# A change to a kernel

A Trainium2 kernel in raw Bass for eight cores. Each change is traced through the code before it is run; then its result is given, and at the end why.

## The inputs

From the reference program:

~~~python
kernel_name = 'mk_macaron_d1_jaxref_r8_aea259'
_drawn_inputs = setup_inputs
def setup_inputs(seed: int=0):
    np.random.seed(seed)
    _w = jnp.asarray
    def _L0_attn_setup():
        import jax, jax.numpy as jnp
        import numpy as np
        NUM_HEADS = 16
        key = jax.random.key(seed)
        ks = jax.random.split(key, 11)
        B, S, D = (4, 128, 128)
        M = 128
        hd = D // NUM_HEADS
        s = 0.02
        return {'x': jax.random.normal(ks[0], (B, S, D), jnp.float32), 'Wq': jax.random.normal(ks[1], (D, D), jnp.float32) * s, 'bq': jax.random.normal(ks[2], (D,), jnp.float32) * s, 'Wk': jax.random.normal(ks[3], (D, D), jnp.float32) * s, 'bk': jax.random.normal(ks[4], (D,), jnp.float32) * s, 'Wv': jax.random.normal(ks[5], (D, D), jnp.float32) * s, 'bv': jax.random.normal(ks[6], (D,), jnp.float32) * s, 'Wo': jax.random.normal(ks[7], (D, D), jnp.float32) * s, 'bo': jax.random.normal(ks[8], (D,), jnp.float32) * s, 'rel_k': jax.random.normal(ks[9], (2 * M + 1, hd), jnp.float32), 'rel_v': jax.random.normal(ks[10], (2 * M + 1, hd), jnp.float32)}
    _L0_attn_in = _L0_attn_setup()
    def _L0_ffn_setup():
        import jax, jax.numpy as jnp
        import numpy as np
        HIDDEN = 128
        INTER = 512
        key = jax.random.key(seed)
        k1, k2, k3, k4, k5 = jax.random.split(key, 5)
        hidden_states = jax.random.normal(k1, (4, 256, HIDDEN), dtype=jnp.float32)
        W1 = jax.random.normal(k2, (HIDDEN, INTER), dtype=jnp.float32) * (1.0 / np.sqrt(HIDDEN))
        b1 = jax.random.normal(k3, (INTER,), dtype=jnp.float32) * 0.02
        W2 = jax.random.normal(k4, (INTER, HIDDEN), dtype=jnp.float32) * (1.0 / np.sqrt(INTER))
        b2 = jax.random.normal(k5, (HIDDEN,), dtype=jnp.float32) * 0.02
        return {'hidden_states': hidden_states, 'W1': W1, 'b1': b1, 'W2': W2, 'b2': b2}
    _L0_ffn_in = _L0_ffn_setup()
    _d = {'L0_attn_x': _L0_attn_in['x'], 'L0_attn_Wq': _L0_attn_in['Wq'], 'L0_attn_bq': _L0_attn_in['bq'], 'L0_attn_Wk': _L0_attn_in['Wk'], 'L0_attn_bk': _L0_attn_in['bk'], 'L0_attn_Wv': _L0_attn_in['Wv'], 'L0_attn_bv': _L0_attn_in['bv'], 'L0_attn_Wo': _L0_attn_in['Wo'], 'L0_attn_bo': _L0_attn_in['bo'], 'L0_attn_rel_k': _L0_attn_in['rel_k'], 'L0_attn_rel_v': _L0_attn_in['rel_v'], 'L0_ffn_W1': _L0_ffn_in['W1'], 'L0_ffn_b1': _L0_ffn_in['b1'], 'L0_ffn_W2': _L0_ffn_in['W2'], 'L0_ffn_b2': _L0_ffn_in['b2']}
    _x0 = _d['L0_attn_x']
    _d['L0_attn_x'] = jax.random.normal(jax.random.fold_in(jax.random.key(seed), 1), (8, 512, 128), dtype=_x0.dtype)
    del _x0
    return _d
def setup_inputs(seed=0):
    import zlib
    import numpy as np
    out = dict(_drawn_inputs(seed))
    spreads = {}
    factors = {'L0_attn_Wq': 6.465,
     'L0_attn_bq': 8.0,
     'L0_attn_Wk': 8.0,
     'L0_attn_bk': 8.0,
     'L0_attn_Wv': 7.096,
     'L0_attn_bv': 8.0,
     'L0_attn_bo': 3.181,
     'L0_attn_rel_k': 5.117,
     'L0_ffn_b1': 5.104,
     'L0_ffn_b2': 3.433}
    for name, (base, spread) in spreads.items():
        noise = np.random.default_rng([zlib.crc32(name.encode()), seed]).standard_normal(out[name].shape)
        drawn = base * np.exp(spread * noise) if base else spread * noise
        out[name] = jnp.asarray(drawn.astype(out[name].dtype))
    for name, factor in factors.items():
        out[name] = (out[name] * factor).astype(out[name].dtype)
    return out
~~~

## The kernel

This version passes the check below. Parts that the changes do not touch are left out, as marked.

~~~python
from contextlib import ExitStack
import numpy as np
import concourse.bass as bass
from concourse import mybir
F32 = mybir.dt.float32
BF16 = mybir.dt.bfloat16
ALU = mybir.AluOpType
ACT = mybir.ActivationFunctionType
AX = mybir.AxisListType.X
CORES = 8
P = 128
S, D = 512, 128
H, HD = 16, 8
INTER = 512
REL = 128
NC = S // P
UQ = 32
UPG = P // UQ
UNITS = S // UQ
COLS = H * UQ
HALF_S = S // 2
EPS = 1e-5
SCALE = float(HD) ** -0.5
PAIRS = [(0, 0), (0, 1), (0, 2), (1, 0), (1, 1), (1, 2), (2, 0), (2, 1)]
PARTS = 3
NP = len(PAIRS)
Q_ROWS = [slice(0, 3), slice(3, 6), slice(6, 8)]
HALF = NP * HD
TR0, TRW = 512, 1024
NEARW = 2 * REL + 1
TV0 = 2 * P - 1
TVW = 3 * P
QUAD = 4
TILES = P // (QUAD * HD)
ROWQ = QUAD * TILES
SUM_ROW = 3 * HD
W_BUFS = 3
WARM_NORM, WARM_SPLIT, WARM_END = (7, 3), 4, 2
def seat(h):
    return (h // 3, h % 3, 0) if h < 12 else (h - 12, 0, 1)
BY_QUADRANT = sorted(range(H), key=lambda h: (seat(h)[2], seat(h)[1], seat(h)[0]))
def small_constants():
# ... lines 43 to 55 left out
    for place in range(3):
        sel[p, p // HALF, place, HD * place + p % HD] = 1
    return np.ascontiguousarray(np.concatenate(
        [ident, part, own.reshape(P, -1), gather.reshape(P, -1), sel.reshape(P, -1)], axis=1))
def stack_constants():
    p, r = np.arange(P)[:, None], np.arange(P)[None, :]
    head, hp, pair = p % 32 // HD, r // HALF, np.array(PAIRS)[r % NP]
    same_d = p % HD == (r % HALF) // NP
    mats = [same_d & (head == 2 * al + hp) & (pair[:, :, 1] == i) for al in range(2) for i in range(PARTS)]
    mats += [same_d & (head == beta) & (pair[:, :, 0] == i) for beta in range(4) for i in range(PARTS)]
    one = np.where(np.concatenate(mats, axis=1), 0x3F80, 0).astype(np.uint16)
    return np.ascontiguousarray(one).view(np.float32)
CW = small_constants().shape[1]
C_PART, C_OWN = P, P + PARTS
C_GATHER = C_OWN + 2 * QUAD
C_SEL = C_GATHER + 2 * (P + H)
SEL_K, SEL_R, SEL_N = 0, 6, 18
def build(nc, x, wqT, wkT, wvT, woT, bq, bk, bv, bo, relk_rows, relv_ext, w1, b1, w2, b2, cst, stk, out):
    with ExitStack() as ctx:
        def sb(name, shape, dt=F32):
            return ctx.enter_context(nc.sbuf_tensor(name, shape, dt))
        def ps(name, shape):
            return ctx.enter_context(nc.psum_tensor(name, shape, F32))
        def sem(name):
            return ctx.enter_context(nc.semaphore(name))
        stack_q = nc.dram_tensor("stack_q", (3, H, HD, NP, S), BF16).ap()
        w1_sb = sb("w1_sb", [P, INTER])
        w2_sb = sb("w2_sb", [P, NC, D])
        wq_sb, wk_sb, wv_sb, wo_sb = (sb(n, [P, D]) for n in ("wq_sb", "wk_sb", "wv_sb", "wo_sb"))
        b1_sb = sb("b1_sb", [P, NC])
# ... lines 86 to 105 left out
        xn3T = sb("xn3T", [P, P])
        h3T = [sb(f"h3T{i}", [P, NC, P]) for i in range(2)]
        x2 = [sb(f"x2_{i}", [P, D]) for i in range(NC)]
        out_sb = [sb(f"out_sb{i}", [P, D]) for i in range(NC)]
        k2 = sb("k2", [P, H // 2, S], BF16)
        qh = sb("qh", [P, 2, H, P], BF16)
# ... lines 112 to 125 left out
        def room(buf, sizes):
            flat, at = w[buf][:].rearrange("p c h q -> p (c h q)"), np.cumsum([0] + sizes)
            return [flat[:, int(a):int(z)] for a, z in zip(at, at[1:])]
        x_in, xb, relk_f, relk_rest, relk_mix, relk_part, kp, k_rest = room(
            1, [S, S, NEARW, NEARW, NEARW, NEARW, PARTS * S // 2, S])
        x_in, xb = (t.rearrange("p (c d) -> p c d", c=NC) for t in (x_in, xb))
        relk_part = relk_part.bitcast(BF16)[:, 0:NEARW]
        stk_f, qp, qe, qo, q_rest = room(2, [SEL_N * P // 2] + 3 * [PARTS * S // 2] + [S])
        stk_bf = stk_f.bitcast(BF16).rearrange("p (n r) -> p n r", n=SEL_N)
        kp, qp, qe, qo = (t.bitcast(BF16).rearrange("p (i s) -> p i s", i=PARTS) for t in (kp, qp, qe, qo))
        ps_s = ps("ps_s", [P, NC * COLS])
        ps_x = ps("ps_x", [P, 4 * 512])
        ps_m = ps_x[:, 0:512]
        ps_r = ps_x[:, 512:1024]
        def ps_o(G):
            return ps_x[:, 1024:1536] if G < NC - 1 else ps_s[:, 3 * COLS:4 * COLS]
        def post(G, i, n=P):
            if G == NC - 1:
                bank = (ps_s[:, 2 * COLS:3 * COLS], ps_s[:, 0:COLS], ps_s[:, COLS:2 * COLS], ps_m)[i]
                return bank[:, 0:n]
            return ps_x[:, 1536 + P * i:1536 + P * i + n]
        x_loaded, cst_loaded, up_loaded, down_loaded = sem("x_loaded"), sem("cst_loaded"), sem("up_loaded"), sem("down_loaded")
        qkv_loaded, stk_loaded, relk_loaded = sem("qkv_loaded"), sem("stk_loaded"), sem("relk_loaded")
        late_loaded, tv_loaded = sem("late_loaded"), sem("tv_loaded")
        zeros_set, halves_set, zeroed, qeo_zeroed = sem("zeros_set"), sem("halves_set"), sem("zeroed"), sem("qeo_zeroed")
        ones_set, seats_set = sem("ones_set"), sem("seats_set")
        stats, var_made, rstds, xn_made = sem("stats"), sem("var_made"), sem("rstds"), sem("xn_made")
        transposed, xnT_made = sem("transposed"), sem("xnT_made")
        up_done, relu_done, down_done = sem("up_done"), sem("relu_done"), sem("down_done")
        half_made, xb_made, x1_made, x1_biased = sem("half_made"), sem("xb_made"), sem("x1_made"), sem("x1_biased")
        q_done, k_done, later_q_done, v_done = sem("q_done"), sem("k_done"), sem("later_q_done"), sem("v_done")
        k_part, q_part = [[sem(f"{n}_part{i}") for i in range(PARTS)] for n in "kq"]
        k_left, q_left, later_q, later_q_left = sem("k_left"), sem("q_left"), sem("later_q"), sem("later_q_left")
        q_low, even_odd = sem("q_low"), [sem("even_odd1"), sem("even_odd2")]
        tr_step = sem("tr_step")
        bias_row_done, bias_row_made, bias_summed = sem("bias_row_done"), sem("bias_row_made"), sem("bias_summed")
        q_stacked, k_stacked = sem("q_stacked"), sem("k_stacked")
        q_cast_act, q_cast_dve, k_cast_act, k_cast_dve = sem("q_cast_act"), sem("q_cast_dve"), sem("k_cast_act"), sem("k_cast_dve")
        v_laid = [sem("v_pad_laid"), sem("v_far_laid")]
        q_stored = sem("q_stored")
        q_ready = [sem(f"q_ready{g}") for g in range(NC)]
        scored, evacuated = sem("scored"), sem("evacuated")
        mtmp_made, maxed, max_known = sem("mtmp_made"), sem("maxed"), sem("max_known")
        max_turned, top_made, max_copied = sem("max_turned"), sem("top_made"), sem("max_copied")
        shifted, exped = sem("shifted"), sem("exped")
        rel_done = sem("rel_done")
        masked, w_read, o_done, o_copied = sem("masked"), sem("w_read"), sem("o_done"), sem("o_copied")
        compacted, rden_made, att_made = sem("compacted"), sem("rden_made"), sem("att_made")
        att_turned, attT_made = sem("att_turned"), sem("attT_made")
        projected, x2_transposed = sem("projected"), sem("x2_transposed")
        x2_up_done, x2_down_done = sem("x2_up_done"), sem("x2_down_done")
        x2_made, x2_stats, x2_rstd, xn3_made = sem("x2_made"), sem("x2_stats"), sem("x2_rstd"), sem("xn3_made")
        x2_var, x2_biased = sem("x2_var"), sem("x2_biased")
        xn3T_made, h3_made, h3_last, fin_made = sem("xn3T_made"), sem("h3_made"), sem("h3_last"), sem("fin_made")
        out_stored = sem("out_stored")
        x_t = x.rearrange("(t p) d -> p t d", p=P)
        out_t = out.rearrange("(t p) d -> t p d", p=P)
        cst_loads = [(cst_sb[:, 0:C_GATHER], cst[:, 0:C_GATHER])]
        up_loads = [(w1_sb[:], w1), (b1_sb[:], b1)]
        relk_loads = [(relk_f, relk_rows)]
        down_loads = [(w2_sb[:], w2.rearrange("(c p) d -> p c d", p=P)), (b2_sb[:], b2)]
        qkv_loads = [(wk_sb[:], wkT), (wq_sb[:], wqT), (bk_sb[:], bk), (bq_sb[:], bq), (wv_sb[:], wvT), (bv_sb[:], bv)]
        late_loads = [(cst_sb[:, C_GATHER:CW], cst[:, C_GATHER:CW]), (bo_sb[:], bo), (wo_sb[:], woT)]
        tv_loads = [(tv[:], bass.AP(relv_ext.tensor, 0, [[HD, P], [1, TVW * HD]]))]
        N_LATE = len(late_loads) + NC
        def at_least(e, s, n):
            if n > 0:
                e.wait_ge(s, n)
        def lay_values(n):
            src, dst = ps_o(0).rearrange("p (c h d) -> p c h d", c=NC, d=HD), (v_pad, v_far)[n]
            for place in range(4):
                lo, hi, step = (place, 12, 3) if place < 3 else (12, H, 1)
                c0 = HD * (place % 3)
                yield dst[:, :, lo:hi:step, c0:c0 + HD], src[:, :, lo:hi:step, :]
        LAST_HALVES = [slice(NC // 2, NC), slice(0, NC // 2)]
        CHUNK_HALVES = [((0, 1), (2, 3))] * (NC - 1) + [((2, 3), (0, 1))]
        LATER = [slice(P, 2 * P), slice(2 * P, S)]
        N_STORED = 16 * 3 * PARTS
        def cast_queries(copy, share, of_heads):
            rows = slice(HALF * share, HALF * share + HALF)
            src = ps_x[rows].rearrange("r (h q) -> r h q", h=H)
            if of_heads:
                return copy(qh[rows, 0].rearrange("r (a hp) q -> r hp a q", hp=2)[:, share],
                            src.rearrange("r (a hp) q -> r hp a q", hp=2)[:, share])
            return copy(qq[rows, 0].rearrange("r h (q two) -> r two h q", two=2)[:, share],
                        src.rearrange("r h (q two) -> r two h q", two=2)[:, share])
        K_SHARE = [4, 6]
        def cast_keys(copy, share, hf):
            pairs = (slice(0, K_SHARE[hf]), slice(K_SHARE[hf], H // 2))[share]
            bank = (ps_s, ps_x)[hf].rearrange("p (a s) -> p a s", s=HALF_S)
            return copy(k2[:, pairs, HALF_S * hf:HALF_S * (hf + 1)], bank[:, pairs])
        def load_queries(sp, g, pause=False):
            q = slice(P * g, P * g + P)
            for hp in range(2):
                rows = slice(HALF * hp, HALF * hp + HALF)
                if pause and hp:
                    sp.wait_ge(scored, NC * (UPG * (g - 1) + 1) + 2)
                sp.dma_start(qh[rows, g % 2].rearrange("r (a hp) q -> r hp a q", hp=2)[:, hp],
                             stack_q[0].rearrange("(a hp) d c s -> hp (d c) a s", hp=2)[hp][:, :, q]
                             ).then_inc(q_ready[g], 16)
                if pause:
                    sp.wait_ge(scored, NC * (UPG * (g - 1) + hp) + NC)
                sp.dma_start(qq[rows, g % 2], stack_q[1 + hp].rearrange("h d c s -> (d c) h s")[:, :, q]
                             ).then_inc(q_ready[g], 16)
        block = ctx.enter_context(nc.Block())
        @block.sync
        def _(sp):
            sp.dma_start(x_in, x_t).then_inc(x_loaded, 16)
            for loads, loaded in ((cst_loads, cst_loaded), (up_loads, up_loaded), (relk_loads, relk_loaded), (down_loads, down_loaded),
                                  ([(stk_f, stk)], stk_loaded), (qkv_loads, qkv_loaded), (tv_loads, tv_loaded), (late_loads, late_loaded)):
                for dst, src in loads:
                    sp.dma_start(dst, src).then_inc(loaded, 16)
            for c in range(NC):
                sp.dma_start(relv_far[:, c, :],
                             bass.AP(relv_ext.tensor, c // 2 * 2 * TV0 * HD, [[0, P], [1, HD]])).then_inc(late_loaded, 16)
            for n, cols in enumerate(LATER):
                for i, pairs in enumerate(Q_ROWS):
                    sp.wait_ge(even_odd[n], 2 * (i + 1))
                    for k, src in enumerate((qp, qe, qo)):
                        sp.dma_start(stack_q[k].rearrange("h d c s -> (h d) c s")[:, pairs, cols],
                                     src[:, i:i + 1, cols].to_broadcast([P, len(range(NP)[pairs]), cols.stop - cols.start])
                                     ).then_inc(q_stored, 16)
                if n == 0:
                    sp.wait_ge(q_stored, N_STORED)
                    load_queries(sp, 1)
            sp.wait_ge(q_stored, 2 * N_STORED)
            for g in range(2, NC):
                sp.wait_ge(scored, NC * UPG * (g - 1))
                load_queries(sp, g, pause=g == NC - 1)
            for G in range(NC):
                sp.wait_ge(fin_made, G + 1)
                sp.dma_start(out_t[G], out_sb[G][:]).then_inc(out_stored, 16)
            sp.wait_ge(out_stored, 16 * NC)
        @block.tensor
        def _(pe):
            def transpose_half(i, hf):
                for m in (2 * hf, 2 * hf + 1):
                    pe.wait_ge(xn_made, NC * i + m + 1)
                    bank = ps_s[:, HALF_S * hf:HALF_S * hf + HALF_S] if i else ps_x[:, 512 * hf:512 * hf + HALF_S]
                    mm = pe.transpose(bank[:, P * (m % 2):P * (m % 2) + P], xn4[i][:, m, :], ident)
                mm.then_inc(transposed, 1)
            def warm(n, bank):
                for _ in range(n):
                    pe.matmul(bank, zeros[:, 0:P], zeros[:], start=True, stop=True)
            def stack_queries(i):
                pe.wait_ge(q_part[i], 1)
                for beta in range(4):
                    for b in range(4):
                        mm = pe.matmul(ps_x[:, 512 * b + P * beta:512 * b + P * beta + P],
                                       stk_bf[32 * b:32 * b + 32, SEL_R + PARTS * beta + i, :], qp[32 * b:32 * b + 32, i, 0:P],
                                       start=(i == 0 and beta == 0), stop=(i == PARTS - 1 and beta == 3), skip_group_check=True)
                if i == PARTS - 1:
                    mm.then_inc(q_stacked, 1)
            def stack_keys(hf):
                for i in range(PARTS):
                    pe.wait_ge(k_part[i], hf + 1)
                    for al in range(2):
                        for b in range(4):
                            mm = pe.matmul((ps_s, ps_x)[hf][:, 512 * b + HALF_S * al:512 * b + HALF_S * (al + 1)],
                                           stk_bf[32 * b:32 * b + 32, SEL_K + PARTS * al + i, :],
                                           kp[32 * b:32 * b + 32, i, HALF_S * hf:HALF_S * (hf + 1)],
                                           start=(i == 0 and al == 0), stop=(i == PARTS - 1 and al == 1), skip_group_check=True)
                mm.then_inc(k_stacked, 1)
            def project_later_queries():
                pe.matmul(ps_r[:, 0:HALF_S], wq_sb[:], xnT[1][:, HALF_S:S], start=True, stop=True).then_inc(later_q_done, 1)
            def project_value_bias():
                pe.wait_ge(late_loaded, 16 * N_LATE)
                pe.matmul(ps_s[:, S:S + P], bv_sb[:].to_broadcast([P, P]), wo_sb[:],
                          start=True, stop=True).then_inc(bias_row_done, 1)
            def project_values():
                for c in range(NC):
                    mm = pe.matmul(ps_o(0)[:, P * c:P * c + P], xnT[1][:, P * c:P * c + P], wv_sb[:], start=True, stop=True)
                mm.then_inc(v_done, 1)
            def scores(t, chunks):
# ... lines 300 to 302 left out
                for c in chunks:
# ... lines 304 to 310 left out
                    if abs(c - g) <= 1:
                        cols = bank.rearrange("p (h q) -> p h q", h=H)
                        for q in range(0, UQ, 2):
                            j0 = P * (c - g) - UQ * j - q + TR0
                            mm = pe.matmul(cols[:, :, q:q + 2], tr[:, j0:j0 + P],
                                           qq[:, g % 2, :, UQ * j + q:UQ * j + q + 2],
                                           start=False, stop=(q == UQ - 2), skip_group_check=True)
                    else:
                        j0 = TRW - P if c > g else 0
                        mm = pe.matmul(bank, tr[:, j0:j0 + P], qq[:, g % 2, :, UQ * j:UQ * j + UQ],
                                       start=False, stop=True, skip_group_check=True)
                    mm.then_inc(scored, 1)
            def turn(u):
                pe.wait_ge(maxed, u + 1)
                at_least(pe, max_copied, u)
                for b in range(UPG):
                    mm = pe.transpose(ps_m[:, P * b:P * b + P], mx[u % 2][:, P * b:P * b + P], ident)
                mm.then_inc(max_turned, 1)
            def spread_max(u):
                pe.wait_ge(top_made, u + 1)
                for b in range(UPG):
                    mm = pe.transpose(ps_m[:, P * b:P * b + P], top[u % 2][:, b:b + 1].to_broadcast([P, P]), ident)
                mm.then_inc(max_known, 1)
            def values(G, chunks):
                first, last = CHUNK_HALVES[G][0][0], CHUNK_HALVES[G][1][-1]
                pe.wait_ge(exped, UPG * (G + 1) + (1 if G == NC - 1 and last in chunks else 0))
                if first in chunks:
                    if G < NC - 1:
                        at_least(pe, o_copied, G)
                    else:
                        pe.wait_ge(evacuated, 2 * UNITS)
                    if G == 0:
                        for laid in v_laid:
                            pe.wait_ge(laid, 4)
                for c in chunks:
                    v = v_far if abs(c - G) > 1 else v_pad
                    for n, h in enumerate(BY_QUADRANT):
                        quad, _, region = seat(h)
# ... lines 349 to 353 left out
            def relative(u):
                G, j = divmod(u, UPG)
                pe.wait_ge(exped, u + 1)
                if u == 0:
                    pe.wait_ge(later_q, 1)
                    pe.wait_ge(tv_loaded, 16)
                    pe.wait_ge(late_loaded, 16 * N_LATE)
                if j == 0:
                    at_least(pe, masked, 2 * G)
                near = [c for c in range(NC) if abs(c - G) <= 1]
                for op in range(UQ // ROWQ * j, UQ // ROWQ * (j + 1)):
                    for c in near:
                        for jj in range(TILES):
                            q0 = ROWQ * op + QUAD * jj
                            i0 = P * (c - G) - q0 + TV0 - (QUAD - 1)
                            mm = pe.matmul(ps_r[32 * jj:32 * jj + 32, H * QUAD * op:H * QUAD * (op + 1)],
                                           tv[:, HD * i0:HD * (i0 + QUAD)], w[G % W_BUFS][:, c, :, q0:q0 + QUAD],
                                           start=(c == near[0]), stop=(c == near[-1]))
                mm.then_inc(rel_done, 1)
            def select(G):
                pe.wait_ge(masked, 2 * (G + 1))
                for n in range(0, H, 4):
                    for pair in range(2):
                        for h in BY_QUADRANT[n:n + 4]:
                            quad, place, region = seat(h)
                            cols = ps_o(G)[32 * quad:32 * quad + 32, P * region:P * region + P]
                            mm = pe.matmul(cols.rearrange("p (o a r) -> p o a r", a=2, r=2 * QUAD)[:, :, pair],
                                           sel[:, pair, place, :], rown[:, h].rearrange("p (o r) -> p o r", r=2 * QUAD),
                                           start=False, stop=(region == 1 and pair == 1), skip_group_check=True)
                mm.then_inc(o_done, 1)
            def compact(G):
                pe.wait_ge(o_copied, G + 1)
                if G < NC - 1:
                    at_least(pe, fin_made, G)
                for region in range(2):
                    mm = pe.matmul(post(G, 0, P + H), o_sb[:, region, :], gather[:, region, :],
                                   start=(region == 0), stop=(region == 1))
                mm.then_inc(compacted, 1)
            def turn_attention(G):
                pe.wait_ge(att_made, G + 1)
                pe.transpose(post(G, 2), att[:], ident).then_inc(att_turned, 1)
            def project(G):
                pe.wait_ge(attT_made, G + 1)
                pe.matmul(post(G, 0), attT[:], wo_sb[:], start=True, stop=True).then_inc(projected, 1)
            def transpose_x2(G):
                pe.wait_ge(xn3_made, G + 1)
                pe.transpose(post(G, 0), xn3[:], ident).then_inc(x2_transposed, 1)
            def up(G):
                pe.wait_ge(xn3T_made, G + 1)
                for i in range(NC):
                    mm = pe.matmul(post(G, i), w1_sb[:, P * i:P * i + P], xn3T[:], start=True, stop=True)
                    if i == NC - 1 or G == NC - 1:
                        mm.then_inc(x2_up_done, 1)
            def down(G):
                if G < NC - 1:
                    pe.wait_ge(h3_made, G + 1)
                for i in range(NC):
                    if G == NC - 1:
                        pe.wait_ge((h3_made, h3_last)[i % 2], (G + 1, 1)[i % 2] + i // 2)
                    mm = pe.matmul(post(G, 0), h3T[G % 2][:, i, :], w2_sb[:, i, :], start=(i == 0), stop=(i == NC - 1))
                mm.then_inc(x2_down_done, 1)
            pe.wait_ge(zeros_set, 1)
            pe.wait_ge(cst_loaded, 16)
            for hf in range(2):
                transpose_half(0, hf)
            pe.wait_ge(up_loaded, 16 * len(up_loads))
            for hf in range(2):
                pe.wait_ge(xnT_made, hf + 1)
                for i in range(NC):
                    mm = pe.matmul(ps_s[:, HALF_S * (NC * hf + i):HALF_S * (NC * hf + i + 1)], w1_sb[:, P * i:P * i + P],
                                   xnT[0][:, HALF_S * hf:HALF_S * (hf + 1)], start=True, stop=True)
                    if i % 2 == 1:
                        mm.then_inc(up_done, 1)
            pe.wait_ge(down_loaded, 16 * len(down_loads))
            for hf in range(2):
                pe.wait_ge(relu_done, hf + 1)
                for m in (2 * hf, 2 * hf + 1):
                    for i in range(NC):
                        mm = pe.matmul(ps_x[:, 512 * (2 + hf) + P * (m % 2):512 * (2 + hf) + P * (m % 2) + P],
                                       hT[:, i, P * m:P * m + P], w2_sb[:, i, :], start=(i == 0), stop=(i == NC - 1))
                mm.then_inc(down_done, 1)
            pe.wait_ge(qkv_loaded, 16 * len(qkv_loads))
            for hf in range(2):
                warm(WARM_NORM[hf], ps_x[:, S * hf:S * hf + S])
                transpose_half(1, hf)
                pe.wait_ge(xnT_made, 2 + hf + 1)
                if hf == 0:
                    pe.matmul(ps_s[:, S:S + HALF_S], wq_sb[:], xnT[1][:, 0:HALF_S], start=True, stop=True).then_inc(q_done, 1)
                pe.matmul(ps_s[:, S * (2 + hf):S * (2 + hf) + HALF_S], wk_sb[:],
                          xnT[1][:, HALF_S * hf:HALF_S * (hf + 1)], start=True, stop=True).then_inc(k_done, 1)
            pe.wait_ge(stk_loaded, 16)
            pe.wait_ge(x1_made, 2)
            for i in range(PARTS):
                stack_queries(i)
            pe.wait_ge(q_left, 1)
            pe.wait_ge(k_left, 2)
            project_value_bias()
            warm(WARM_SPLIT, ps_s[:, 0:S])
            pe.wait_ge(bias_row_made, 1)
            stack_keys(0)
            pe.wait_ge(q_cast_act, 2)
            pe.wait_ge(q_cast_dve, 2)
            stack_keys(1)
            pe.wait_ge(tr_step, TR_STEPS)
            pe.wait_ge(k_cast_act, 1)
            pe.wait_ge(k_cast_dve, 1)
            scores(0, (0, 1))
            pe.wait_ge(k_cast_act, 2)
            pe.wait_ge(k_cast_dve, 2)
            scores(0, (2, 3))
            scores(1, (0, 1))
# ... lines 465 to 527 left out
            turn(11)
            values(1, CHUNK_HALVES[1][0])
            scores(14, (0, 1))
            values(1, CHUNK_HALVES[1][1])
            transpose_x2(0)
            spread_max(11)
            scores(14, (2, 3))
            turn(12)
            up(0)
            select(1)
            spread_max(12)
            down(0)
            scores(15, (0, 1))
            turn(13)
            compact(1)
            relative(8)
            spread_max(13)
            turn_attention(1)
            scores(15, (2, 3))
            turn(14)
            project(1)
            relative(9)
            spread_max(14)
            values(2, CHUNK_HALVES[2][0])
            relative(10)
            turn(15)
            transpose_x2(1)
            relative(11)
            up(1)
            spread_max(15)
            values(2, CHUNK_HALVES[2][1])
            relative(12)
            select(2)
            down(1)
            relative(13)
            compact(2)
            relative(14)
            values(3, CHUNK_HALVES[3][0])
            relative(15)
            values(3, CHUNK_HALVES[3][1])
            turn_attention(2)
            select(3)
            project(2)
            warm(WARM_END, ps_r)
            compact(3)
            warm(2 * WARM_END, ps_r)
            turn_attention(3)
            transpose_x2(2)
            project(3)
            up(2)
            transpose_x2(3)
            up(3)
            down(2)
            down(3)
        @block.scalar
        def _(act):
            def copy_half(i, hf):
                act.wait_ge(transposed, 2 * i + hf + 1)
                bank = ps_s[:, HALF_S * hf:HALF_S * hf + HALF_S] if i else ps_x[:, 512 * hf:512 * hf + HALF_S]
                act.copy(xnT[i][:, HALF_S * hf:HALF_S * (hf + 1)], bank).then_inc(xnT_made, 1)
            def evacuate(t, pair):
                g, j = divmod(t, UPG)
                if j == 0 and pair == 0:
                    at_least(act, w_read, g - W_BUFS + 1)
                    if g == 2:
                        act.wait_ge(q_stored, 2 * N_STORED)
                act.wait_ge(scored, NC * t + 2 * pair + 2)
                dst = w[g % W_BUFS][:, 2 * pair:2 * pair + 2, :, UQ * j:UQ * j + UQ].rearrange("p c h q -> p (c h) q")
                src = ps_s[:, 2 * COLS * pair:2 * COLS * (pair + 1)].rearrange("p (a q) -> p a q", q=UQ)
                act.copy(dst, src).then_inc(evacuated, 1)
            def exponent(u, chunks=slice(0, NC)):
                g, j = divmod(u, UPG)
                second = int(chunks == LAST_HALVES[1])
                act.wait_ge(shifted, u + 1 + second)
                v = w[g % W_BUFS][:, chunks, :, UQ * j:UQ * j + UQ].rearrange("p c h q -> p (c h) q")
                act.activation(v, v, ACT.Exp, scale=SCALE).then_inc(exped, 1)
            def copy_max(u):
                act.wait_ge(max_known, u + 1)
                at_least(act, shifted, u - 1)
                act.copy(mb[u % 2][:], ps_m).then_inc(max_copied, 1)
            def copy_o(G):
                act.wait_ge(o_done, G + 1)
                at_least(act, compacted, G)
                act.copy(o_sb[:].rearrange("p r q -> p (r q)"), ps_o(G)[:, 0:2 * P]).then_inc(o_copied, 1)
            def copy_attention(G):
                act.wait_ge(att_turned, G + 1)
                at_least(act, projected, G)
                act.copy(attT[:], post(G, 2)).then_inc(attT_made, 1)
            def copy_x2(G):
                act.wait_ge(x2_transposed, G + 1)
                act.copy(xn3T[:], post(G, 0)).then_inc(xn3T_made, 1)
            def relu(G):
                act.wait_ge(x2_up_done, G + 1)
                for i in range(NC):
                    ins = act.activation(h3T[G % 2][:, i, :], post(G, i), ACT.Relu, bias=b1_sb[:, i:i + 1])
                ins.then_inc(h3_made, 1)
            def relu_last():
                for i in (0, 2):
                    act.wait_ge(x2_up_done, NC + i)
                    act.activation(h3T[(NC - 1) % 2][:, i, :], post(NC - 1, i), ACT.Relu,
                                   bias=b1_sb[:, i:i + 1]).then_inc(h3_made, 1)
            for hf in range(2):
                copy_half(0, hf)
            for hf in range(2):
                for i in range(NC):
                    act.wait_ge(up_done, 2 * hf + i // 2 + 1)
                    ins = act.activation(hT[:, i, HALF_S * hf:HALF_S * (hf + 1)],
                                         ps_s[:, HALF_S * (NC * hf + i):HALF_S * (NC * hf + i + 1)], ACT.Relu,
                                         bias=b1_sb[:, i:i + 1])
                ins.then_inc(relu_done, 1)
            act.wait_ge(tr_step, 8)
            for n in range(2):
                rows, a, z = slice(HALF * n, HALF * n + HALF), TR0 - REL + n, TR0 + REL + n
                act.copy(tr[rows, 0:a], tr[rows, a:a + 1].to_broadcast([HALF, a])).then_inc(tr_step, 1)
                act.copy(tr[rows, z + 1:TRW], tr[rows, z:z + 1].to_broadcast([HALF, TRW - z - 1])).then_inc(tr_step, 1)
            def upper_queries():
                act.wait_ge(q_done, 1)
                act.activation(qp[:, 0, 0:HALF_S], ps_s[:, S:S + HALF_S], ACT.Identity, bias=bq_sb[:, 0:1]).then_inc(q_part[0], 1)
            def middle_queries():
                act.wait_ge(q_left, 1)
                act.copy(qp[:, 1, 0:HALF_S], q_rest[:, 0:HALF_S]).then_inc(q_part[1], 1)
            def upper_keys(hf):
                act.wait_ge(k_done, hf + 1)
                act.activation(kp[:, 0, HALF_S * hf:HALF_S * (hf + 1)], ps_s[:, S * (2 + hf):S * (2 + hf) + HALF_S],
                               ACT.Identity, bias=bk_sb[:, 0:1]).then_inc(k_part[0], 1)
            def middle_keys(hf):
                cols = slice(HALF_S * hf, HALF_S * (hf + 1))
                act.wait_ge(k_left, hf + 1)
                act.copy(kp[:, 1, cols], k_rest[:, cols]).then_inc(k_part[1], 1)
            def query_cast(of_heads):
                act.wait_ge(q_stacked, 1)
                cast_queries(act.copy, 0, of_heads).then_inc(q_cast_act, 1)
            def key_cast(hf):
                act.wait_ge(k_stacked, hf + 1)
                cast_keys(act.copy, 0, hf).then_inc(k_cast_act, 1)
            def later_queries():
                act.wait_ge(later_q_done, 1)
                act.activation(q_rest[:, HALF_S:S], ps_r[:, 0:HALF_S], ACT.Identity, bias=bq_sb[:, 0:1]).then_inc(later_q, 1)
                act.wait_ge(later_q, 1)
                act.copy(qp[:, 0, HALF_S:S], q_rest[:, HALF_S:S]).then_inc(q_part[0], 1)
            def near_values():
                act.wait_ge(seats_set, 1)
                act.wait_ge(v_done, 1)
                for dst, src in lay_values(0):
                    act.copy(dst, src).then_inc(v_laid[0], 1)
            def later_middle():
                act.wait_ge(later_q_left, 1)
                act.copy(qp[:, 1, HALF_S:S], q_rest[:, HALF_S:S]).then_inc(q_part[1], 1)
# ... lines 676 to 776 left out
        def _(dve):
            def moments(i, src, chunks):
                lo, hi = chunks[0], chunks[-1] + 1
                n0 = 2 * NC * i + 2 * lo
                for m in chunks:
                    dve.bn_stats(st4[:, m, :], src[:, m, :]).then_inc(stats, 1)
                for k, m in enumerate(chunks):
                    dve.wait_ge(stats, n0 + k + 1)
                    dve.bn_aggr(mv4[:, m, :], st4[:, m, :]).then_inc(stats, 1)
                dve.wait_ge(stats, n0 + 2 * len(chunks))
                dve.tensor_scalar(var4[:, lo:hi], mv4[:, lo:hi, 1], EPS, None, ALU.add).then_inc(var_made, 1)
            def normalise(i, src, chunks):
                dve.wait_ge(rstds, 1 if i == 0 else 2 + chunks[0] // 2)
                for m in chunks:
                    dve.tensor_scalar(xn4[i][:, m, :], src[:, m, :], mv4[:, m, 0:1], rstd4[:, m:m + 1],
                                      ALU.subtract, ALU.mult).then_inc(xn_made, 1)
            def first_residual(hf):
                dve.wait_ge(down_done, hf + 1)
                dve.wait_ge(xb_made, 1)
                dve.scalar_tensor_tensor(out=x1[:, 2 * hf:2 * hf + 2, :],
                                         in0=ps_x[:, 512 * (2 + hf):512 * (2 + hf) + HALF_S].rearrange("p (m d) -> p m d", m=2),
                                         scalar=0.5, in1=xb[:, 2 * hf:2 * hf + 2, :],
                                         op0=ALU.mult, op1=ALU.add).then_inc(x1_made, 1)
            def left_queries():
                dve.wait_ge(q_part[0], 1)
                dve.scalar_tensor_tensor(out=q_rest[:, 0:HALF_S], in0=ps_s[:, S:S + HALF_S], scalar=bq_sb[:, 0:1],
                                         in1=qp[:, 0, 0:HALF_S], op0=ALU.add, op1=ALU.subtract).then_inc(q_left, 1)
            def left_keys(hf):
                cols = slice(HALF_S * hf, HALF_S * (hf + 1))
                dve.wait_ge(k_part[0], hf + 1)
                dve.scalar_tensor_tensor(out=k_rest[:, cols], in0=ps_s[:, S * (2 + hf):S * (2 + hf) + HALF_S],
                                         scalar=bk_sb[:, 0:1], in1=kp[:, 0, cols],
                                         op0=ALU.add, op1=ALU.subtract).then_inc(k_left, 1)
            def lower_queries():
                dve.wait_ge(q_part[1], 1)
                dve.tensor_tensor(qp[:, 2, 0:P], q_rest[:, 0:P], qp[:, 1, 0:P], ALU.subtract).then_inc(q_part[2], 1)
            def lower_keys():
                dve.wait_ge(k_part[1], 1)
                dve.tensor_tensor(kp[:, 2, 0:HALF_S], k_rest[:, 0:HALF_S], kp[:, 1, 0:HALF_S], ALU.subtract).then_inc(k_part[2], 1)
            def query_cast(of_heads):
                dve.wait_ge(q_stacked, 1)
                cast_queries(dve.tensor_copy, 1, of_heads).then_inc(q_cast_dve, 1)
            def key_cast(hf):
                dve.wait_ge(k_stacked, hf + 1)
                cast_keys(dve.tensor_copy, 1, hf).then_inc(k_cast_dve, 1)
            def far_values():
                dve.wait_ge(seats_set, 1)
                dve.wait_ge(late_loaded, 16 * N_LATE)
                dve.wait_ge(v_done, 1)
                dve.wait_ge(v_laid[0], 4)
                for dst, src in lay_values(1):
                    ends = relv_far[:].unsqueeze(2).to_broadcast(list(src.shape))
                    dve.tensor_tensor(dst, src, ends, ALU.add).then_inc(v_laid[1], 1)
            def mask(G, parities):
                dve.wait_ge(rel_done, UPG * (G + 1))
                at_least(dve, o_done, G)
                for parity in parities:
                    own_cols = rown[:].rearrange("p h (o j q) -> p h o j q", j=2, q=QUAD)[:, :, :, parity]
                    keep = own[:, parity, :].unsqueeze(1).unsqueeze(1).to_broadcast([P, H, P // ROWQ, QUAD])
                    dve.tensor_tensor(own_cols, ps_r.rearrange("p (o h q) -> p h o q", h=H, q=QUAD), keep,
                                      ALU.mult).then_inc(masked, 1)
            def pair_max(t):
# ... lines 839 to 841 left out
                if t == 0:
                    for n in range(2):
                        dve.wait_ge(evacuated, n + 1)
                        dve.tensor_tensor(mtmp[:, n], v[:, 2 * n], v[:, 2 * n + 1], ALU.max).then_inc(mtmp_made, 1)
                else:
                    dve.wait_ge(evacuated, 2 * t + 2)
                    dve.tensor_tensor(mtmp[:].rearrange("p c h q -> p (c h) q"),
                                      v[:, 0:2].rearrange("p c h q -> p (c h) q"),
                                      v[:, 2:4].rearrange("p c h q -> p (c h) q"), ALU.max).then_inc(mtmp_made, 1)
            def unit_max(t):
                dve.wait_ge(mtmp_made, t + 2)
                at_least(dve, max_turned, t - 1)
                dve.tensor_tensor(mx[t % 2][:], mtmp[:, 0].rearrange("p h q -> p (h q)"),
                                  mtmp[:, 1].rearrange("p h q -> p (h q)"), ALU.max).then_inc(maxed, 1)
            def top_of(u):
                dve.wait_ge(max_turned, u + 1)
                at_least(dve, max_known, u - 1)
                dve.reduce_max(top[u % 2][:], ps_m.rearrange("p (b k) -> p b k", b=UPG), axis=AX).then_inc(top_made, 1)
            def shift(u, chunks=slice(0, NC)):
                g, j = divmod(u, UPG)
                dve.wait_ge(max_copied, u + 1)
                v = w[g % W_BUFS][:, chunks, :, UQ * j:UQ * j + UQ]
                m = mb[u % 2][:].rearrange("p (h q) -> p h q", h=H).unsqueeze(1)
                m = m.to_broadcast([P, chunks.stop - chunks.start, H, UQ])
                dve.tensor_tensor(v, v, m, ALU.subtract).then_inc(shifted, 1)
            def invert_sums(G):
                dve.wait_ge(compacted, G + 1)
                at_least(dve, att_made, G)
                dve.reciprocal(rden[:], post(G, 0, P + H)[:, P:P + H]).then_inc(rden_made, 1)
            def attention(G):
                dve.wait_ge(rden_made, G + 1)
                at_least(dve, att_turned, G)
                dve.tensor_tensor(att[:].rearrange("p (h d) -> p h d", d=HD),
                                  post(G, 0).rearrange("p (h d) -> p h d", d=HD),
                                  rden[:].unsqueeze(2).to_broadcast([P, H, HD]), ALU.mult).then_inc(att_made, 1)
            def second_residual(G):
                dve.wait_ge(projected, G + 1)
                dve.wait_ge(x1_biased, 1)
                dve.tensor_tensor(x2[G][:], post(G, 0), x1[:, G, :], ALU.add).then_inc(x2_made, 1)
            def second_moments(G):
                dve.wait_ge(x2_made, G + 1)
                dve.bn_stats(st[:], x2[G][:]).then_inc(x2_stats, 1)
                dve.wait_ge(x2_stats, 2 * G + 1)
                dve.bn_aggr(mv[:], st[:]).then_inc(x2_stats, 1)
                dve.wait_ge(x2_stats, 2 * G + 2)
                dve.tensor_scalar(var[:], mv[:, 1:2], EPS, None, ALU.add).then_inc(x2_var, 1)
            def second_norm(G):
                dve.wait_ge(x2_rstd, G + 1)
                at_least(dve, x2_transposed, G)
                dve.tensor_scalar(xn3[:], x2[G][:], mv[:, 0:1], rstd[:, 0:1],
                                  ALU.subtract, ALU.mult).then_inc(xn3_made, 1)
            def finish(G):
                dve.wait_ge(x2_down_done, G + 1)
                dve.wait_ge(x2_biased, G + 1)
                dve.scalar_tensor_tensor(out=out_sb[G][:], in0=post(G, 0), scalar=0.5, in1=x2[G][:],
                                         op0=ALU.mult, op1=ALU.add).then_inc(fin_made, 1)
            dve.memset(zeros[:], 0.0).then_inc(zeros_set, 1)
            dve.memset(qh[:, 0].rearrange("p h q -> p (h q)").bitcast(F32), 0.0).then_inc(zeroed, 1)
            dve.memset(qq[:, 0].rearrange("p h q -> p (h q)").bitcast(F32), 0.0).then_inc(zeroed, 1)
            dve.wait_ge(x_loaded, 16)
            moments(0, x_in, range(NC))
            normalise(0, x_in, range(NC))
            dve.wait_ge(cst_loaded, 16)
            dve.wait_ge(relk_loaded, 16)
            dve.tensor_copy(relk_part, relk_f).then_inc(tr_step, 1)
            dve.wait_ge(tr_step, 1)
            dve.tensor_tensor(relk_rest, relk_f, relk_part, ALU.subtract).then_inc(tr_step, 1)
            dve.tensor_scalar(relk_mix, relk_part, part[:, 0:1], None, ALU.mult).then_inc(tr_step, 1)
            dve.wait_ge(tr_step, 3)
            dve.tensor_copy(relk_part, relk_rest).then_inc(tr_step, 1)
            dve.wait_ge(tr_step, 4)
            dve.tensor_tensor(relk_rest, relk_rest, relk_part, ALU.subtract).then_inc(tr_step, 1)
            dve.scalar_tensor_tensor(out=relk_mix, in0=relk_part, scalar=part[:, 1:2], in1=relk_mix,
                                     op0=ALU.mult, op1=ALU.add).then_inc(tr_step, 1)
            dve.wait_ge(tr_step, 6)
            for n in range(2):
                rows, j0 = slice(HALF * n, HALF * n + HALF), TR0 - REL + n
                dve.scalar_tensor_tensor(out=tr[rows, j0:j0 + NEARW], in0=relk_rest[rows], scalar=part[rows, 2:3],
                                         in1=relk_mix[rows], op0=ALU.mult, op1=ALU.add).then_inc(tr_step, 1)
            first_residual(0)
            dve.wait_ge(x1_made, 1)
            moments(1, x1, range(0, 2))
            first_residual(1)
            normalise(1, x1, range(0, 2))
            dve.wait_ge(x1_made, 2)
            moments(1, x1, range(2, 4))
            normalise(1, x1, range(2, 4))
            dve.wait_ge(qkv_loaded, 16 * len(qkv_loads))
            left_queries()
            left_keys(0)
            lower_queries()
            lower_keys()
            left_keys(1)
            query_cast(True)
            query_cast(False)
            key_cast(0)
            key_cast(1)
            def bias_x1():
                dve.wait_ge(bias_summed, 1)
                dve.tensor_tensor(x1[:], x1[:], bo_sb[:].unsqueeze(1).to_broadcast([P, NC, D]), ALU.add).then_inc(x1_biased, 1)
            def relu_rest():
                for i in (1, 3):
                    dve.wait_ge(x2_up_done, NC + i)
                    dve.tensor_scalar(h3T[(NC - 1) % 2][:, i, :], post(NC - 1, i), b1_sb[:, i:i + 1], 0.0, ALU.add,
                                      ALU.max).then_inc(h3_last, 1)
            pair_max(0)
            unit_max(0)
# ... lines 949 to 1043 left out
        def _(pool):
            def root(norm, lo, hi):
                pool.wait_ge(var_made, norm)
                pool.tensor_tensor(rstd4[:, lo:hi], var4[:, lo:hi], minus_half[:, lo:hi], ALU.pow).then_inc(rstds, 1)
            def later_block(n):
                cols = LATER[n]
                for i in range(PARTS):
                    pool.wait_ge(q_part[i] if i < 2 else q_low, n + 1)
                    for k, dst in enumerate((qe, qo)):
                        pool.tensor_copy(dst[:, i, cols].rearrange("p (s two) -> p s two", two=2)[:, :, k],
                                         qp[:, i, cols].rearrange("p (s two) -> p s two", two=2)[:, :, k]
                                         ).then_inc(even_odd[n], 1)
                    if i == 1:
                        pool.tensor_tensor(qp[:, 2, cols], q_rest[:, cols], qp[:, 1, cols], ALU.subtract).then_inc(q_low, 1)
# ... lines 1058 to 1071 left out
            for dst in (v_pad, v_far):
                for place in range(4):
                    lo, hi, step = (place, 12, 3) if place < 3 else (12, H, 1)
                    c1 = SUM_ROW + place % 3
                    ins = pool.memset(dst[:, :, lo:hi:step, c1:c1 + 1], 1.0)
            ins.then_inc(seats_set, 1)
            for dst in (qe, qo):
                pool.memset(dst.rearrange("p i s -> p (i s)").bitcast(F32), 0.0).then_inc(qeo_zeroed, 1)
# ... lines 1080 to 1089 left out
            def later_left():
                pool.wait_ge(later_q, 1)
                pool.wait_ge(q_part[0], 2)
                pool.tensor_tensor(q_rest[:, HALF_S:S], q_rest[:, HALF_S:S], qp[:, 0, HALF_S:S],
                                   ALU.subtract).then_inc(later_q_left, 1)
            def root_x2(G):
                pool.wait_ge(x2_var, G + 1)
                pool.tensor_tensor(rstd[:], var[:], minus_half[:, 0:1], ALU.pow).then_inc(x2_rstd, 1)
            def bias_x2(G):
                pool.wait_ge(xn3_made, G + 1)
                pool.tensor_tensor(x2[G][:], x2[G][:], b2_half[:], ALU.add).then_inc(x2_biased, 1)
            later_left()
            later_block(1)
# ... lines 1103 to 1110 left out
TR_STEPS = 12
ZEROED = 3
def kernel(**inputs):
# ... lines 1114 to 1116 left out
    def rows(v):
        return np.broadcast_to(v, (P, v.shape[0]))
    shared = {
        "wqT": a["attn_Wq"].T, "wkT": a["attn_Wk"].T, "wvT": a["attn_Wv"].T, "woT": a["attn_Wo"].T,
# ... lines 1121 to 1129 left out
    args = [nc.dram_tensor(k, v.shape, mybir.dt.from_np(v.dtype), kind="ExternalInput").ap()
            for k, v in maps[0].items()]
    out = nc.dram_tensor("out", (S, D), F32, kind="ExternalOutput").ap()
    build(nc, *args, out)
    r = run_bass_kernel_spmd(nc, maps, core_ids=list(range(CORES)))
    return np.stack([r.results[c]["out"] for c in range(CORES)])
~~~

## The check

Each version is built for the chip and then run in the instruction-level simulator with its race detector on. The run must end, and the outputs must be finite and agree with the reference within bounds. A version can fail by a data race, a semaphore race, a deadlock, NaN or inf, wrong values, a read of memory that it has not written, or a refusal by the build. The simulator fills memory that was never written with NaN and refuses most reads of bytes that still belong to an earlier tile.

## Change 1, to the kernel above

~~~diff
--- before.py
+++ after.py
@@ -404,14 +404,17 @@
                     mm = pe.matmul(post(G, i), w1_sb[:, P * i:P * i + P], xn3T[:], start=True, stop=True)
                     if i == NC - 1 or G == NC - 1:
                         mm.then_inc(x2_up_done, 1)
-            def down(G):
-                if G < NC - 1:
+            def down(G, products=range(NC)):
+                if G < NC - 2:
                     pe.wait_ge(h3_made, G + 1)
-                for i in range(NC):
+                for i in products:
+                    if G == NC - 2:
+                        pe.wait_ge(h3_made, G + 1 + i)
                     if G == NC - 1:
-                        pe.wait_ge((h3_made, h3_last)[i % 2], (G + 1, 1)[i % 2] + i // 2)
+                        pe.wait_ge((h3_made, h3_last)[i % 2], (G + NC, 1)[i % 2] + i // 2)
                     mm = pe.matmul(post(G, 0), h3T[G % 2][:, i, :], w2_sb[:, i, :], start=(i == 0), stop=(i == NC - 1))
-                mm.then_inc(x2_down_done, 1)
+                if NC - 1 in products:
+                    mm.then_inc(x2_down_done, 1)
             pe.wait_ge(zeros_set, 1)
             pe.wait_ge(cst_loaded, 16)
             for hf in range(2):
@@ -575,9 +578,10 @@
             transpose_x2(2)
             project(3)
             up(2)
+            down(2, range(0, 3))
             transpose_x2(3)
+            down(2, range(3, NC))
             up(3)
-            down(2)
             down(3)
         @block.scalar
         def _(act):
@@ -620,7 +624,8 @@
                 act.wait_ge(x2_up_done, G + 1)
                 for i in range(NC):
                     ins = act.activation(h3T[G % 2][:, i, :], post(G, i), ACT.Relu, bias=b1_sb[:, i:i + 1])
-                ins.then_inc(h3_made, 1)
+                    if i == NC - 1 or G == NC - 2:
+                        ins.then_inc(h3_made, 1)
             def relu_last():
                 for i in (0, 2):
                     act.wait_ge(x2_up_done, NC + i)
~~~

### Trace

**Step 1. The diff, hunk by hunk.**
- Hunk 1 alters `down`. It gains `products`, the single wait covers only G < 2, and G = 2 waits per product on `h3_made >= G + 1 + i`. G = 3's even products wait on base `G + NC`. `x2_down_done` is incremented only when product 3 is in the call. It touches `post(G, 0)`, `h3T[G % 2]`, `w2_sb`, `h3_made`, `h3_last` and `x2_down_done`.
- Hunk 2 alters TensorE order: `up(2)`, `down(2, range(0, 3))`, `transpose_x2(3)`, `down(2, range(3, NC))`, `up(3)`, `down(3)`.
- Hunk 3 alters `relu`. For G = 2 each of the four activations increments `h3_made`; for other G only the last does.

**Step 2. Do the counts of `h3_made` agree?**
`relu(0)` brings it to 1 and `relu(1)` to 2. For G = 2 the condition `i == NC - 1 or G == NC - 2` holds on every trip: i = 0 gives 3, i = 1 gives 4, i = 2 gives 5, i = 3 gives 6. `relu_last` adds 7 for i = 0 and 8 for i = 2.

On TensorE, `down(0)` waits for 1 and `down(1)` for 2. `down(2)` waits for 3, 4, 5 in the first call and 6 in the second. `down(3)` waits for G + NC = 7 at i = 0, `h3_last` 1 at i = 1, `h3_made` 8 at i = 2 and `h3_last` 2 at i = 3. Every `h3_made` value names exactly one activation. All `h3_made` increments come from ScalarE, whose queue is strict FIFO, so no other increment can meet them. The counts are right.

**Step 3. `x2_down_done`.**
`range(0, 3)` does not contain 3, so the first call adds nothing. `range(3, 4)` does, so the second call adds 1. The defaults of `down(0)`, `down(1)` and `down(3)` contain 3. The total after `down(2)` is 3, as `finish(2)` asks with `wait_ge(x2_down_done, G + 1)`. In both calls `mm` is bound. Nothing is lost here.

**Step 4. Does splitting the accumulation group damage the sum?**
For G = 2, product 0 has `start=True`, products 1 and 2 accumulate, and product 3 arrives later with `stop=True`. Between them stands `transpose_x2(3)`, which writes `post(3, 0)` = `ps_s[:, 2 * COLS:3 * COLS]`, another bank. A `first_mm` clears written-bits only in its own bank, so the bits of `ps_x[:, 1536:1664]` survive. `up(3)` comes after product 3 and writes `ps_s` banks and `ps_m`. The sum holds.

**Step 5. Is `xn3T` or `h3T` overwritten too early?**
`copy_x2(3)` waits for `x2_transposed` 4, which follows `up(2)` in TensorE program order, and matmuls complete in that order. So `xn3T` has been read by then. `h3T[0]` is written by `relu(2)` after `x2_up_done` 3, later than `down(0)`. `relu_last` writes `h3T[1]`, last read by `down(1)`, which precedes `up(2)`. Each activation's slice is finished before its matching product reads it, by the counts of Step 2.

**Step 6. Can the new order stop the machine?**
`down(2, range(0, 3))` now waits for three activations of `relu(2)` before `transpose_x2(3)` is issued. `relu(2)` needs only `x2_up_done` 3, from `up(2)`. If ScalarE's order put `copy_x2(3)` before `relu(2)`, each would wait on the other. The main ScalarE sequence is in the lines left out, so this stays open and is not guessed at. On VectorE, the norm for G = 3 needs `x2_transposed` 3 and the reciprocal root, neither of which comes from `down(2)`. The placement of `finish(2)` is likewise not shown. However, in the earlier order `x2_down_done` 3 came after `transpose_x2(3)` and after `up(3)`, so `finish(2)` must already have stood behind the VectorE work those needed.

**Step 7. Which bank do the G = 2 products touch?**
`post(G, i)` for G < 3 returns `ps_x[:, 1536 + P * i:1536 + P * i + n]`. `ps_x` has 2048 fp32 columns in four banks of 512, so the last bank is columns 1536 to 2047. For G = 2:
- `post(2, 0)` is 1536 to 1663.
- `post(2, 1)` is 1664 to 1791.
- `post(2, 2)` is 1792 to 1919.
- `post(2, 3)` is 1920 to 2047.

All four lie in one 2 KiB bank, over all 128 partitions and so in all four quadrants.

**Step 8. Who uses that bank while `down(2)` starts?**
ScalarE runs `ins = act.activation(h3T[G % 2][:, i, :], post(G, i), ACT.Relu, ...)` for i = 0, 1, 2, 3. With i = 0 complete, `h3_made` is 3. TensorE's wait for product 0 is `h3_made >= 2 + 1 + 0 = 3`, so it passes, and the matmul writes 1536 to 1663. ScalarE's next activation reads 1664 to 1791 of the same bank, and no wait separates the two.

Middle trip: product 1 is released at 4, while the read of `post(2, 2)` is running. Product 2 is released at 5, while the read of `post(2, 3)` is running. Product 3 waits for 6, after all reads.

Does another line order them? `relu(2)` waits only once, on `x2_up_done`, before its loop. It has no wait between activations, and TensorE has no other wait. The old text had `pe.wait_ge(h3_made, G + 1)` with one increment after the last activation, so every read had ended before the first write. That ordering is gone.

**Step 9. Do disjoint columns excuse it?**
No bytes are shared, so the values read would be intact if only addresses mattered. The Trainium skill's PSUM page says that TensorE writing and ScalarE reading one bank and quadrant at the same time is a collision, even at disjoint columns, and that guarding must be by bank rather than address. The rest of the kernel follows this. `far_values` waits for `v_laid[0]` to reach 4 although both sides only read `ps_o(0)`, and `up_done` is incremented once per pair of halves, which is one bank.

G = 3 is different: its `post(3, i)` are four separate banks, `ps_s` banks 2, 0 and 1 and `ps_m`. `relu_last` and `relu_rest` can therefore be taken product by product. Its product 0 writes `ps_s` bank 2, whose only activation read is i = 0, finished at 7. The per-product scheme is sound there and unsound at G = 2.

**Step 10. Remaining places.**
`up(3)` begins only after product 3 of G = 2, and it writes no column of the shared bank. The operand shapes and dtypes of the products are unchanged, so nothing new meets a build rule. No new buffer is added.

**Step 11. Weighing.**
The counts, the split group and the buffers hold. The possible mutual wait of Step 6 rests on unseen lines, and nothing printed shows it. The fault that stands is Step 8: `down(2)` products 0 to 2 write the bank at `ps_x[:, 1536:2048]` while `relu(2)` still reads it from ScalarE, unordered. It is present as soon as `relu(2)` comes before `copy_x2(3)`, which the new order needs in order to progress at all. The forecast is a PSUM bank conflict, reported as a data race.

Verdict before the run: it fails with a data race (chance of passing: 6 in 100).

### Result

The version failed with a data race.

~~~text
PsumBankConflict: PSUM bank conflict (core 0): PE WRITE(ps_x) and the earlier Activation READ(ps_x) both use PSUM bank 7, partitions 0-31, and nothing orders them: the earlier instruction is Activation instruction #122 and engine PE is only synchronized with Activation instructions through #119.
Prior Instruction I-2792 : ACT Activation out=[dt.float32@h3T0_set+384:[[512, 128], [1, 128]]] in=[dt.float32@ps_x_set+1920:[[2048, 128], [1, 128]], dt.float32@b1_sb_set+3:[[4, 128], [1, 1]], 1, 0] func=ActivationFunctionType.Relu  update:S[h3_made]++1
Current Instruction I-2515 :  PE Matmult wait:S[h3_made]>=3 out=[dt.float32@ps_x_set+1536:[[2048, 128], [1, 128]]] in=[dt.float32@w2_sb_set:[[512, 128], [1, 128]], dt.float32@h3T0_set:[[512, 128], [1, 128]]] start_tensor_calc=True stop_tensor_calc=False tile_size=(128, 128) tile_position=(0, 0) 
~~~

## Trying a fix

Step 8 found it: I-2515, product 0 of `down(2)`, writes `ps_x+1536` after `h3_made>=3`, while I-2792, `relu(2)` at i = 3, reads `ps_x+1920`, both in bank 7. A separate sum bank keeps the per-product waits; `ps_r` is free once `select(3)` has waited for `masked`.

~~~diff
--- before.py
+++ after.py
@@ -145,4 +145,6 @@
                 return bank[:, 0:n]
             return ps_x[:, 1536 + P * i:1536 + P * i + n]
+        def down_sum(G):
+            return ps_r[:, 0:P] if G == NC - 2 else post(G, 0)
         x_loaded, cst_loaded, up_loaded, down_loaded = sem("x_loaded"), sem("cst_loaded"), sem("up_loaded"), sem("down_loaded")
         qkv_loaded, stk_loaded, relk_loaded = sem("qkv_loaded"), sem("stk_loaded"), sem("relk_loaded")
@@ -413,5 +415,5 @@
                     if G == NC - 1:
                         pe.wait_ge((h3_made, h3_last)[i % 2], (G + NC, 1)[i % 2] + i // 2)
-                    mm = pe.matmul(post(G, 0), h3T[G % 2][:, i, :], w2_sb[:, i, :], start=(i == 0), stop=(i == NC - 1))
+                    mm = pe.matmul(down_sum(G), h3T[G % 2][:, i, :], w2_sb[:, i, :], start=(i == 0), stop=(i == NC - 1))
                 if NC - 1 in products:
                     mm.then_inc(x2_down_done, 1)
@@ -899,5 +901,5 @@
                 dve.wait_ge(x2_down_done, G + 1)
                 dve.wait_ge(x2_biased, G + 1)
-                dve.scalar_tensor_tensor(out=out_sb[G][:], in0=post(G, 0), scalar=0.5, in1=x2[G][:],
+                dve.scalar_tensor_tensor(out=out_sb[G][:], in0=down_sum(G), scalar=0.5, in1=x2[G][:],
                                          op0=ALU.mult, op1=ALU.add).then_inc(fin_made, 1)
             dve.memset(zeros[:], 0.0).then_inc(zeros_set, 1)
~~~

`relu(2)` keeps bank 7 and the sum goes to bank 5. `select(3)` waits for `masked` 8, so `mask(3)` has read `ps_r`; the later `warm` calls write it from TensorE, ahead of product 0. `finish(2)` reads the new place after `x2_down_done` 3. The counts stay. I-2792 ran with product 0 still pending, so `relu(2)` precedes `copy_x2(3)`. The remaining risk is a late user of `ps_r` in left-out lines, which is unlikely. Chance of passing: 91 in 100.

The patched version passed the check.

The pass bears out both the bank conflict and the guess that no left-out line uses `ps_r` late. The patched version was not run on a chip. The patch cures the fault: the sum leaves the bank that `relu(2)` reads, with no wait added. It gives up no part of the change: the per-product waits and the split around `transpose_x2(3)` stay. It only occupies `ps_r` until `finish(2)` has read the sum.

## Why change 1 failed

The rule, from the Trainium skill's PSUM page, is that two engines must be kept apart per bank and quadrant, even at disjoint columns. Before the change `pe.wait_ge(h3_made, G + 1)`, with a single increment after the last activation, ended all reads of the bank before the first write. On a chip an overlap raises `PSUM_COLLISION` and can return wrong data to the read (not run).

The trace in hindsight. The forecast was right. Steps 7 and 8 decided it: they put `post(2, 0)` to `post(2, 3)` in one bank and show that product 0 is released while later reads are pending.

Step 6 left open a mutual wait, because ScalarE's main sequence is not printed. The patched version passes with the same TensorE order and an untouched ScalarE order, so the result settles that doubt: there is no such cycle. Steps 2 to 5, on counts, the split group and buffer reuse, are likewise borne out. The patched version keeps the counts, the split and the buffers, though its G = 2 group stands in another bank.

To carry over. When one wait for a whole loop is split into a wait per piece, check that the pieces another engine still has to read do not share a PSUM bank and quadrant with the output. Disjoint columns are not enough.
